# A change to a kernel

A Trainium2 kernel in Tile for eight cores. Each change is traced through the code before it is run; then its result is given, and at the end why.

## The inputs

From the reference program:

~~~python
kernel_name = 'mk_hybrid_d1_jaxref_r4_a27b57'
~~~

The reference program's inputs, by name, type and shape, before any split over the cores:

~~~text
L0_attn_a_x: bfloat16 [8, 512, 256]
L0_attn_a_Wq: bfloat16 [256, 256]
L0_attn_a_Wkv: bfloat16 [256, 256]
L0_attn_a_Wo: bfloat16 [256, 256]
L0_attn_a_bo: bfloat16 [256]
L0_attn_a_Wo0: bfloat16 [256, 256]
L0_attn_a_bo0: bfloat16 [256]
L0_attn_b_Wr: bfloat16 [256, 256]
L0_attn_b_Wk: bfloat16 [256, 256]
L0_attn_b_Wv: bfloat16 [256, 256]
L0_attn_b_Wg: bfloat16 [256, 256]
L0_attn_b_Wt: bfloat16 [256, 256]
L0_attn_b_Wa: bfloat16 [256, 256]
L0_attn_b_Wb: bfloat16 [256, 256]
L0_attn_b_Wo: bfloat16 [256, 256]
L0_attn_b_conv_w: bfloat16 [256, 1, 4]
L0_attn_b_base_decay: bfloat16 [256]
L0_attn_b_ln_weight: bfloat16 [256]
L0_ffn_w_up: bfloat16 [1024, 256]
L0_ffn_w_down: bfloat16 [256, 1024]
~~~

## The kernel

This version passes the check below.

~~~python
import numpy as np
import ml_dtypes
import concourse.bass as bass
from concourse import mybir
from concourse.kernels.custom_comms.mesh import tile_mesh_allgather_device
A = mybir.AluOpType
F = mybir.ActivationFunctionType
X = mybir.AxisListType.X
f32 = mybir.dt.float32
bf = mybir.dt.bfloat16
u16 = mybir.dt.uint16
NEG = 1.0e30
HTOL, HMAX = 0.5e5, 573.0
RHO0 = 28584.0
GROUPS = (0, 16, 30, 42, 50, 54)
def input_shard_spec():
    return {"L0_attn_a_x": (("core_a", "core_b", "hbm"), None, None)}
def bcast(ap, n, axis):
    a = ap.unsqueeze(axis)
    shape = list(a.shape)
    shape[axis] = n
    return a.to_broadcast(shape)
def _consts():
    p = np.arange(128)
    same = (p[:, None] // 16 == p[None, :] // 16).astype(np.float32)
    ident = np.eye(128, dtype=np.float32)
    ext = np.zeros((128, 16, 128), np.float32)
    for i in range(16):
        ext[:, i, :] = same * (p[None, :] % 16 == i)
    inv_freq = 1.0 / 10000.0 ** (np.arange(0, 16, 2, dtype=np.float32) / 16)
    fr = np.arange(512, dtype=np.float32)[None, :] * inv_freq[(p % 16) % 8][:, None]
    q, k = np.arange(64)[:, None], np.arange(128)[None, :]
    m0 = np.where(k > q, NEG, 0.0)
    m1 = np.where(k - 64 > q, NEG, 0.0)
    masks = np.zeros((128, 2, 4, 128), np.float32)
    masks[:64, 0] = m0[:, None, :]
    masks[:64, 1] = m1[:, None, :]
    irep = np.zeros((128, 128), np.float32)
    irep[:64] = np.tile(np.eye(64), (1, 2))
    eps = np.float32(1e-5)
    ehi = np.float32(ml_dtypes.bfloat16(eps))
    hm = -0.25 * (p[:, None] // 16 == np.arange(8)[None, :]).astype(np.float32)
    b16 = lambda z: np.ascontiguousarray(z.reshape(128, -1)).astype(ml_dtypes.bfloat16)
    first = b16(np.concatenate([ident, irep, masks.reshape(128, -1)], 1))
    late = b16(np.concatenate([-same, same / 16, ident * ehi, ident * (eps - ehi), np.ones((128, 128)), ext.reshape(128, -1)], 1))
    rot = np.concatenate([np.cos(fr), np.sin(fr), hm], 1).astype(np.float32)
    return first, late, rot
def kernel(tc, ins, outs):
    nc = tc.nc
    W = {k.replace("L0_", ""): v[:] for k, v in ins.items()}
    out = outs[0]
    first_np, late_np, rot_np = _consts()
    first_d = nc.inline_tensor(first_np, name="c_first")
    late_d = nc.inline_tensor(late_np, name="c_late")
    rot_d = nc.inline_tensor(rot_np, name="c_rot")
    from contextlib import ExitStack, nullcontext
    from types import SimpleNamespace
    with ExitStack() as top:
        cp = top.enter_context(tc.sbuf_pool(name="cp", bufs=1))
        sm = top.enter_context(tc.sbuf_pool(name="sm", bufs=2))
        early = ExitStack()
        ep = early.enter_context(tc.sbuf_pool(name="ep", bufs=1))
        xr = ep.tile([128, 4, 256], bf, name="xr")
        nc.sync.dma_start(out=xr[:], in_=W["attn_a_x"][0].rearrange("(a p) d -> p a d", p=128))
        wq = ep.tile([128, 2, 2, 256], bf, name="wq")
        nc.sync.dma_start(out=wq[:, 1], in_=W["attn_a_Wkv"].rearrange("(a p) d -> p a d", p=128))
        nc.sync.dma_start(out=wq[:, 0], in_=W["attn_a_Wq"].rearrange("(a p) d -> p a d", p=128))
        cf = cp.tile([128, 256], bf, name="cf")
        nc.sync.dma_start(out=cf[:], in_=first_d[:, 0:256])
        mk = ep.tile([64, 1024], bf, name="mk")
        nc.sync.dma_start(out=mk[:], in_=first_d[0:64, 256:1280])
        rot = ep.tile([128, rot_np.shape[1]], f32, name="rot")
        nc.sync.dma_start(out=rot[:], in_=rot_d[:, :])
        cl = cp.tile([128, late_np.shape[1]], bf, name="cl")
        tu = ep.tile([128, 2, 1024], bf, name="tu")
        td = ep.tile([128, 8, 256], bf, name="td")
        wbT = cp.tile([128, 8, 2, 256], bf, name="wbT")
        nc.sync.dma_start_transpose(out=tu[:], in_=W["ffn_w_up"])
        nc.sync.dma_start_transpose(out=td[:], in_=W["ffn_w_down"])
        nc.sync.dma_start(out=cl[:], in_=late_d[:, :])
        for j, nm in enumerate(("Wb", "Wa", "Wv", "Wk", "Wt", "Wr", "Wg", "Wo")):
            nc.sync.dma_start_transpose(out=wbT[:, j], in_=W["attn_b_" + nm])
        wo = ep.tile([128, 2, 2, 256], bf, name="wo")
        for j, nm in enumerate(("attn_a_Wo0", "attn_a_Wo")):
            v = W[nm].rearrange("(a r d) o -> a d r o", r=2, d=16)
            for a in range(8):
                nc.sync.dma_start(out=wo[a * 16:(a + 1) * 16, j], in_=v[a])
        bo = ep.tile([1, 2, 256], bf, name="bo")
        nc.gpsimd.dma_start(out=bo[:, 0], in_=W["attn_a_bo0"].unsqueeze(0))
        nc.gpsimd.dma_start(out=bo[:, 1], in_=W["attn_a_bo"].unsqueeze(0))
        cw = cp.tile([128, 2, 4], bf, name="cw")
        nc.sync.dma_start(out=cw[:], in_=W["attn_b_conv_w"].rearrange("(a p) o k -> p a (o k)", p=128))
        bd = cp.tile([128, 2], bf, name="bd")
        nc.sync.dma_start(out=bd[:], in_=W["attn_b_base_decay"].rearrange("(a p) -> p a", p=128))
        lnw = ep.tile([128, 256], bf, name="lnw")
        nc.sync.dma_start(out=lnw[:], in_=W["attn_b_ln_weight"].unsqueeze(0).to_broadcast([128, 256]))
        ident = cf[:, 0:128]
        irep = cf[0:64, 128:256]
        masks = mk[:].rearrange("p (m k) -> p m k", m=2)
        nblk, blk16, eI, eI2, ones = (cl[:, k * 128:(k + 1) * 128] for k in range(5))
        ext = cl[:, 640:640 + 2048].rearrange("p (i m) -> p i m", i=16)
        cos, sin, hm = rot[:, 0:512], rot[:, 512:1024], rot[:, 1024:1032]
        epst = cp.tile([128, 4], f32, name="epst")
        nc.vector.memset(epst[:, 0:1], 1e-5)
        nc.vector.memset(epst[:, 1:2], 1e-30)
        EPS5, TINY = epst[:, 0:1], epst[:, 1:2]
        trans = SimpleNamespace(ins=None)
        def transposes(ps_pool, dst, srcs, eng):
            n = len(srcs)
            pt = ps_pool.tile([128, 512], bf, name="pt")
            for k, s in enumerate(srcs):
                trans.ins = nc.tensor.transpose(pt[:, k * 128:(k + 1) * 128], s, ident).ins
            src = pt[:, 0:n * 128]
            if len(dst.shape) == 3:
                src = src.rearrange("p (a b) -> p a b", a=dst.shape[1])
            if eng == "v":
                trans.copy = nc.vector.tensor_copy(out=dst, in_=src)
            else:
                nc.scalar.copy(out=dst, in_=src)
        def stats_of(xin):
            mv = sm.tile([128, 4, 2], f32, name="mv")
            st = sm.tile([128, 4, 6], f32, name="st")
            def tile_stats(t, what):
                if "B" in what:
                    nc.vector.bn_stats(out=st[:, t], in_=xin[:, t])
                if "G" in what:
                    nc.vector.bn_aggr(out=mv[:, t], in_=st[:, t])
            return mv, tile_stats
        def stats(xin):
            mv, f = stats_of(xin)
            for t in range(4):
                f(t, "BG")
            return mv
        def normalize(pool, xin, mv, r, nm):
            xn = pool.tile([128, 4, 256], bf, name=nm)
            for t in range(4):
                nc.vector.tensor_scalar(out=xn[:, t], in0=xin[:, t], scalar1=mv[:, t, 0:1], scalar2=r[:, t:t + 1], op0=A.subtract, op1=A.mult)
            return xn
        def to_T(pool, ps_pool, xn, nm):
            xT = pool.tile([128, 2, 512], bf, name=nm)
            for a in range(2):
                transposes(ps_pool, xT[:, a], [xn[:, t, a * 128:(a + 1) * 128] for t in range(4)], "v" if a else "s")
            return xT
        x1 = ep.tile([128, 4, 256], f32, name="x1")
        x2 = cp.tile([128, 4, 256], f32, name="x2")
        x3 = x2
        mine = cp.tile([128, 4, 256], bf, name="mine")
        wuT = cp.tile([128, 2, 1024], bf, name="wuT")
        wdT = cp.tile([128, 8, 256], bf, name="wdT")
        with ExitStack() as es:
            ap = es.enter_context(tc.sbuf_pool(name="ap", bufs=1))
            aw = es.enter_context(tc.sbuf_pool(name="aw", bufs=6))
            ps = es.enter_context(tc.psum_pool(name="ps", bufs=2))
            pss = es.enter_context(tc.psum_pool(name="pss", bufs=4))
            pso = es.enter_context(tc.psum_pool(name="pso", bufs=2))
            mv = stats(xr)
            r = sm.tile([128, 4], f32, name="lnr")
            nc.scalar.activation(out=r[:], in_=mv[:, :, 1], func=F.Sqrt, bias=EPS5)
            nc.vector.reciprocal(out=r[:], in_=r[:])
            xn = normalize(ap, xr, mv, r, "xna")
            xT = to_T(ap, ps, xn, "xTa")
            wrot = ap.tile([128, 2, 2, 256], bf, name="wrot")
            wv = wq[:].rearrange("p m a (h f d) -> p (m a h) f d", f=2, d=8)
            rv = wrot[:].rearrange("p m a (h f d) -> p (m a h) f d", f=2, d=8)
            nc.vector.tensor_scalar(out=rv[:, :, 0], in0=wv[:, :, 1], scalar1=-1.0, scalar2=None, op0=A.mult)
            nc.vector.tensor_copy(out=rv[:, :, 1], in_=wv[:, :, 0])
            qk = []
            for m in (1, 0):
                dst = ap.tile([128, 2, 512], bf, name=f"qk{m}")
                for g in range(2):
                    tt = []
                    for wsrc, tab in ((wq, cos), (wrot, sin)):
                        p_ = pss.tile([128, 512], f32, name="s_ps")
                        for a in range(2):
                            nc.tensor.matmul(p_[:], wsrc[:, m, a, g * 128:(g + 1) * 128], xT[:, a], start=(a == 0), stop=(a == 1))
                        t_ = aw.tile([128, 512], bf, name="rt")
                        nc.vector.tensor_tensor(out=t_[:], in0=p_[:], in1=tab, op=A.mult)
                        tt.append(t_)
                    (nc.vector if g else nc.gpsimd).tensor_tensor(out=dst[:, g], in0=tt[0][:], in1=tt[1][:], op=A.add)
                qk.append(dst)
            kT, qT = qk
            qbd = ap.tile([128, 2, 8, 8, 64], bf, name="qbd")
            for g in range(2):
                for h in range(8):
                    src = qT[:, g].rearrange("p (s q) -> p s q", s=8)
                    if h % 3 == 2:
                        nc.scalar.activation(out=qbd[:, g, :, h, :], in_=src, func=F.Copy, scale=hm[:, h:h + 1])
                    else:
                        nc.vector.tensor_scalar(out=qbd[:, g, :, h, :], in0=src, scalar1=hm[:, h:h + 1], scalar2=None, op0=A.mult)
            onef = ap.tile([128, 128], f32, name="onef")
            nc.gpsimd.memset(onef[:], 1.0)
            for nm, src, dst_ in (("u", tu, wuT), ("d", td, wdT)):
                fl, dst = src[:].rearrange("p a b -> p (a b)"), dst_[:].rearrange("p a b -> p (a b)")
                ac = ap.tile([128, 1], f32, name="ac" + nm)
                nc.scalar.activation(out=dst, in_=fl, func=F.Abs, accum_out=ac[:])
                p_ = pss.tile([128, 512], f32, name="s_ps")
                nc.tensor.matmul(p_[:, 0:1], onef[:], ac[:], start=True, stop=True)
                th = ap.tile([128, 2], f32, name="th" + nm)
                nc.vector.tensor_scalar(out=th[:, 0:1], in0=p_[:, 0:1], scalar1=0.5 / (1024 * 256), scalar2=None, op0=A.mult)
                nc.vector.tensor_scalar(out=th[:, 1:2], in0=p_[:, 0:1], scalar1=-0.5 / (1024 * 256), scalar2=None, op0=A.mult)
                lt = ap.tile([128, 2048], bf, name="lt" + nm)
                nc.gpsimd.tensor_scalar(out=lt[:], in0=fl, scalar1=th[:, 1:2], scalar2=None, op0=A.is_lt)
                nc.gpsimd.tensor_scalar(out=dst, in0=fl, scalar1=th[:, 0:1], scalar2=None, op0=A.is_gt)
                nc.gpsimd.tensor_tensor(out=dst, in0=dst, in1=lt[:], op=A.subtract)
            V = ap.tile([128, 7, 2, 4, 33], bf, name="V")
            nc.gpsimd.memset(V[:, :, :, :, 32:33], 1.0)
            for g in range(2):
                for v0, n in ((0, 4), (4, 3)):
                    pt = ps.tile([128, 512], bf, name="pt")
                    for k in range(n):
                        lo = k * 128 + (64 if v0 else 0)
                        nc.tensor.transpose(pt[:, k * 128:(k + 1) * 128], kT[:, g, lo:lo + 128], ident)
                    for k in range(n):
                        src = pt[:, k * 128:(k + 1) * 128].rearrange("p (a b) -> p a b", a=4)
                        (nc.scalar.copy if v0 else nc.vector.tensor_copy)(out=V[:, v0 + k, g, :, 0:32], in_=src)
            oT = ap.tile([128, 2, 512], bf, name="oTa")
            one_row = cl[0:1, 512:640]
            sps, mxs, Ps, ops = {}, {}, {}, {}
            def window(s):
                if s == 0:
                    return 0, 0, 0, 0
                return (64 * (s - 1), (s - 1) // 2, 1, 64) if s % 2 else (64 * (s - 1), 4 + (s - 2) // 2, 1, 64)
            def scores(i):
                s, g = divmod(i, 2)
                w0, vi, mi, c0 = window(s)
                t_ = pss.tile([128, 512], f32, name="s_ps")
                s_ps = sps[i] = t_[:].rearrange("p (a b) -> p a b", a=4)
                nc.tensor.matmul(s_ps[:, :, c0:128], irep, masks[:, mi].rearrange("p (a k) -> p a k", a=4)[:, :, c0:128], start=True, stop=False, skip_group_check=True)
                for hp in range(4):
                    nc.tensor.matmul(s_ps[:, hp], qbd[:, g, s, 2 * hp:2 * hp + 2, :].rearrange("p a b -> p (a b)"), kT[:, g, w0:w0 + 128], start=False, stop=(hp == 3), skip_group_check=True)
            def row_max(i):
                m_ = aw.tile([128, 4], f32, name="mx")
                mxs[i] = m_[:]
                nc.vector.tensor_reduce(out=mxs[i], in_=sps[i], op=A.min, axis=X)
            def exps(i):
                Ps[i] = aw.tile([128, 4, 128], bf, name="P")
                for hp in range(4):
                    nc.scalar.activation(out=Ps[i][:, hp], in_=sps[i][:, hp], func=F.Exp, scale=-1.0, bias=mxs[i][:, hp:hp + 1])
            def p_trans(i):
                PT = aw.tile([128, 512], bf, name="PT")
                transposes(ps, PT[:], [Ps[i][:, hp] for hp in range(4)], "v")
                Ps[i] = PT
            def attend(i):
                s, g = divmod(i, 2)
                if g == 0:
                    ops[s] = pso.tile([128, 8, 33], f32, name="o_ps")
                for hp in range(4):
                    nc.tensor.matmul(ops[s][:, 4 * g + hp], Ps[i][:, hp * 128:(hp + 1) * 128], V[:, window(s)[1], g, hp], start=(hp == 0 and g == 0), stop=(hp == 3 and g == 1), skip_group_check=True)
            def scale_out(s):
                rs = aw.tile([128, 8], f32, name="rs")
                nc.vector.reciprocal(out=rs[:], in_=ops[s][:, :, 32])
                O = aw.tile([128, 8, 16], bf, name="O")
                for par in range(2):
                    pr = slice(par * 64, par * 64 + 64)
                    nc.vector.tensor_tensor(out=O[pr], in0=ops[s][pr, :, par * 16:par * 16 + 16], in1=bcast(rs[pr], 16, 2), op=A.mult)
                return O
            def o_trans(s, O):
                transposes(ps, oT[:, :, s * 64:(s + 1) * 64], [O[:].rearrange("p a b -> p (a b)")], "s")
            def project(t):
                p_ = pss.tile([128, 512], f32, name="s_ps")
                spans = ((0, 64, 0), (64, 128, 1)) if t == 0 else ((0, 128, 1),)
                for lo, hi, j in spans:
                    for par in range(2):
                        nc.tensor.matmul(p_[lo:hi, 0:256], oT[:, par, t * 128 + lo:t * 128 + hi], wo[:, j, par], start=(par == 0), stop=False)
                    nc.tensor.matmul(p_[lo:hi, 0:256], one_row[:, lo:hi], bo[:, j], start=False, stop=True)
                return p_
            def residual(t, p_):
                nc.vector.tensor_tensor(out=x1[:, t], in0=p_[:, 0:256], in1=xr[:, t], op=A.add)
            E_ = mybir.EngineType
            with tc.manual_schedule(engines={E_.PE, E_.DVE, E_.Activation}):
                scores(0)
                scores(1)
                row_max(0)
                exps(0)
                pend = None
                for i in range(19):
                    if i + 2 < 16:
                        scores(i + 2)
                    if i + 1 < 16:
                        row_max(i + 1)
                        exps(i + 1)
                    if i < 16:
                        p_trans(i)
                    if pend is not None:
                        residual(*pend)
                        pend = None
                    if 1 <= i <= 16:
                        attend(i - 1)
                    if i >= 2 and i % 2 == 0 and (i - 2) // 2 < 8:
                        O = scale_out((i - 2) // 2)
                    if i >= 3 and i % 2 == 1 and (i - 3) // 2 < 8:
                        o_trans((i - 3) // 2, O)
                    if i >= 6 and (i - 6) % 4 == 0:
                        t = (i - 6) // 4
                        pend = (t, project(t))
                residual(*pend) if pend else residual(3, project(3))
        wol = cp.tile([128, 2, 512], bf, name="wol")
        nc.gpsimd.tensor_copy(out=wol[:, :, 0:256], in_=wbT[:, 7])
        nc.gpsimd.tensor_tensor(out=wol[:, :, 256:512], in0=wbT[:, 7], in1=bcast(lnw[:], 2, 1), op=A.mult)
        def warm_pe(pool, n, nm="pp"):
            p_ = pool.tile([128, 512], f32, name=nm)
            for _ in range(n):
                nc.tensor.matmul(p_[:], ident, ext[:, 0:4].rearrange("p a b -> p (a b)"), start=True, stop=True)
        def preload(func, src):
            d = sm.tile([128, 1], f32, name="dummy")
            nc.scalar.activation(out=d[:], in_=src[:, 0:1], func=func, scale=0.0)
        def ffn(xin, xout, tag, after=None, wps=None, mv0=None):
            with ExitStack() as es:
                fp = es.enter_context(tc.sbuf_pool(name="fp" + tag, bufs=1))
                fw = es.enter_context(tc.sbuf_pool(name="fw" + tag, bufs=3))
                ps = es.enter_context(tc.psum_pool(name="fps" + tag, bufs=2))
                psu = es.enter_context(tc.psum_pool(name="fpu" + tag, bufs=3))
                pso = es.enter_context(tc.psum_pool(name="fpo" + tag, bufs=1))
                if after:
                    with tc.issue_after(after.ins):
                        warm_pe(wps, 20, "fpw")
                else:
                    warm_pe(psu, 6)
                mv = mv0 or stats(xin)
                l = sm.tile([128, 4], f32, name="lnl")
                nc.scalar.activation(out=l[:], in_=mv[:, :, 1], func=F.Sqrt)
                vr = sm.tile([128, 4], f32, name="vr")
                nc.scalar.activation(out=vr[:], in_=mv[:, :, 1], func=F.Sqrt, bias=EPS5)
                r = sm.tile([128, 4], f32, name="ffr")
                preload(F.Gelu, vr)
                nc.vector.scalar_tensor_tensor(out=r[:], in0=vr[:], scalar=1e-8, in1=l[:], op0=A.mult, op1=A.add)
                nc.vector.reciprocal(out=r[:], in_=r[:])
                xn = normalize(fp, xin, mv, r, "xnf")
                xT = to_T(fp, ps, xn, "xTf")
                if after:
                    mid = trans.copy
                    with tc.issue_after(trans.ins):
                        warm_pe(wps, 3, "fpw")
                hT = fp.tile([128, 8, 512], bf, name="hT")
                ssq = pso.tile([128, 4], f32, name="ssq")
                for f in range(8):
                    p_ = psu.tile([128, 512], f32, name="pp")
                    for a in range(2):
                        nc.tensor.matmul(p_[:], wuT[:, a, f * 128:(f + 1) * 128], xT[:, a], start=(a == 0), stop=(a == 1))
                    nc.scalar.activation(out=hT[:, f], in_=p_[:], func=F.Gelu)
                    h2 = fw.tile([128, 512], bf, name="h2")
                    nc.vector.tensor_tensor(out=h2[:], in0=hT[:, f], in1=hT[:, f], op=A.mult)
                    for t in range(4):
                        nc.tensor.matmul(ssq[:, t:t + 1], h2[:, t * 128:(t + 1) * 128], ones[:, 0:1], start=(f == 0 and t == 0), stop=(f == 7 and t == 3), skip_group_check=True)
                sc = sm.tile([128, 4], f32, name="fsc")
                nc.scalar.activation(out=sc[:], in_=ssq[:], func=F.Sqrt, scale=1.0 / 1024)
                nc.vector.tensor_scalar(out=sc[:], in0=sc[:], scalar1=1e-8, scalar2=None, op0=A.add)
                nc.vector.reciprocal(out=sc[:], in_=sc[:])
                omv, ostat = (None, None) if after else stats_of(xout)
                with tc.manual_schedule(engines={mybir.EngineType.DVE}):
                    for t in range(4):
                        p_ = psu.tile([128, 512], f32, name="pp")
                        for f in range(8):
                            nc.tensor.matmul(p_[:, 0:256], hT[:, f, t * 128:(t + 1) * 128], wdT[:, f], start=(f == 0), stop=(f == 7))
                        nc.vector.scalar_tensor_tensor(out=xout[:, t], in0=p_[:, 0:256], scalar=sc[:, t:t + 1], in1=xin[:, t], op0=A.mult, op1=A.add)
                        for w in ("", "B0 B1", "G0 G1 B2", "G2 B3 G3")[t].split() if not after else ():
                            ostat(int(w[1]), w[0])
                return mid if after else omv
        mv2 = ffn(x1, x2, "1")
        early.close()
        L, WU, S = 58, 48, 8
        T = L + WU
        CHUNKS = (0, 10, 24, 58)
        KV0, UNITS = 10, ((10, 14, 4), (14, 24, 2), (24, 36, 1), (36, 47, 1), (47, 58, 1))
        SPANS = list(zip(CHUNKS, CHUNKS[1:]))
        C = 2 * S
        with ExitStack() as es:
            bp = es.enter_context(tc.sbuf_pool(name="bp", bufs=1))
            KK = bp.tile([128, L, 9, 2], bf, name="KK")
            BB = bp.tile([128, L, 9, 2], bf, name="BB")
            rT = bp.tile([128, 2, 512], bf, name="rT")
            gT = bp.tile([128, 2, 512], bf, name="gT")
            vL = bp.tile([128, L, 9, 2], bf, name="vL")
            KV = [bp.tile([128, 16, hi - lo, 18], bf, name=f"KV{lo}") for lo, hi in SPANS]
            WR = [bp.tile([128, 16, hi - lo, 18], bf, name=f"WR{lo}") for lo, hi in SPANS]
            xg = bp.tile([128, 4, 256], f32, name="xg")
            kd = [[nc.dram_tensor(f"kd{q}_{lo}", [128, hi - lo, 18], bf) for lo, hi in SPANS] for q in range(2)]
            with ExitStack() as e2:
                pp = e2.enter_context(tc.sbuf_pool(name="pp", bufs=1))
                kL = bp.tile([128, L, 9, 2], bf, name="kL")
                wL = bp.tile([128, L, 9, 2], bf, name="wL")
                for t_ in (kL, vL, wL):
                    nc.gpsimd.memset(t_[:, WU:L, 8, :], 0.0)
                pw = e2.enter_context(tc.sbuf_pool(name="pw", bufs=2))
                ps = e2.enter_context(tc.psum_pool(name="bps", bufs=4))
                warm_pe(ps, 9)
                mv = mv2
                r = sm.tile([128, 4], f32, name="bR")
                nc.scalar.activation(out=r[:], in_=mv[:, :, 1], func=F.Sqrt, bias=EPS5)
                preload(F.Exp, r)
                ri = sm.tile([128, 4], f32, name="bRi")
                nc.vector.reciprocal(out=ri[:], in_=r[:])
                xn = normalize(pp, x2, mv, ri, "xnb")
                xT = pp.tile([128, 2, 515], bf, name="xTb")
                nc.vector.memset(xT[:, :, 0:3], 0.0)
                for a in range(2):
                    transposes(ps, xT[:, a, 3:515], [xn[:, t, a * 128:(a + 1) * 128] for t in range(4)], "v" if a else "s")
                def proj(j, g):
                    p_ = ps.tile([128, 512], f32, name="pp")
                    for a in range(2):
                        nc.tensor.matmul(p_[:], wbT[:, j, a, g * 128:(g + 1) * 128], xT[:, a, 3:515], start=(a == 0), stop=(a == 1))
                    return p_
                def perm(ap_, dst, g):
                    nt = 8 * L
                    yield ap_[:, 0:nt].rearrange("p (s l) -> p l s", l=L), dst[:, :, 0:8, g], lambda o: o[:, 0:nt].rearrange("p (s l) -> p l s", l=L)
                    yield ap_[:, nt:512], dst[:, 0:512 - nt, 8, g], lambda o: o[:, nt:512]
                nbd = pp.tile([128, 2], f32, name="nbd")
                nc.gpsimd.tensor_scalar(out=nbd[:], in0=bd[:], scalar1=-1.0, scalar2=None, op0=A.mult)
                for g in range(2):
                    p_ = proj(3, g)
                    for src, dst, _ in perm(p_[:], kL, g):
                        (nc.vector.tensor_copy if g else nc.scalar.copy)(out=dst, in_=src)
                zs = []
                for g in range(2):
                    p_ = proj(4, g)
                    z = pw.tile([128, 512], f32, name="z")
                    nc.vector.tensor_scalar(out=z[:], in0=p_[:], scalar1=30.0, scalar2=None, op0=A.min)
                    nc.scalar.activation(out=z[:], in_=z[:], func=F.Exp)
                    nc.scalar.activation(out=z[:], in_=z[:], func=F.Exp, scale=-1.0, bias=nbd[:, g:g + 1])
                    zs.append(z)
                for g in range(2):
                    for src, dst, _ in perm(zs[g][:], wL, g):
                        nc.vector.tensor_scalar(out=dst, in0=src, scalar1=0.01, scalar2=0.99, op0=A.max, op1=A.min)
                for g in range(2):
                    p_ = proj(2, g)
                    for src, dst, _ in perm(p_[:], vL, g):
                        nc.vector.tensor_copy(out=dst, in_=src)
                def store(k, q):
                    lo, hi = SPANS[q]
                    nc.sync.dma_start(out=kd[k][q][:, :, :], in_=(kL, wL)[k][:, lo:hi].rearrange("p l s g -> p l (s g)"))
                def repeat(k, q, heads):
                    for h in heads:
                        src = bcast(kd[k][q][h * 16:(h + 1) * 16, :, :].rearrange("i l c -> (i l c)"), 16, 0)
                        nc.sync.dma_start(out=(KV, WR)[k][q][h * 16:(h + 1) * 16].rearrange("p i l c -> p (i l c)"), in_=src)
                with tc.manual_schedule(engines={mybir.EngineType.SP}):
                    store(0, 0)
                    repeat(0, 0, range(3))
                    store(1, 0)
                    repeat(0, 0, range(3, 8))
                    repeat(1, 0, range(8))
                    for q in range(1, len(SPANS)):
                        for k in range(2):
                            store(k, q)
                    for q in range(1, len(SPANS)):
                        for k in range(2):
                            repeat(k, q, range(8))
                for g in range(2):
                    p_ = proj(0, g)
                    kf = pw.tile([128, 512], f32, name="kf")
                    nc.scalar.copy(out=kf[:], in_=p_[:])
                    for src, dst, _ in perm(kf[:], KK, g):
                        nc.gpsimd.tensor_copy(out=dst, in_=src)
                    p2 = proj(1, g)
                    for src, dst, v_ in perm(p2[:], BB, g):
                        nc.vector.tensor_tensor(out=dst, in0=src, in1=v_(kf[:]), op=A.mult)
                    for j, dst in ((5, rT), (6, gT)):
                        p_ = proj(j, g)
                        th = pw.tile([128, 512], f32, name="th")
                        nc.scalar.activation(out=th[:], in_=p_[:], func=F.Tanh, scale=0.5)
                        nc.gpsimd.tensor_scalar(out=dst[:, g], in0=th[:], scalar1=0.5, scalar2=0.5, op0=A.mult, op1=A.add)
                preload(F.Sqrt, th)
                dg = pp.tile([128, 2, 4, 128], bf, name="dg")
                cs = pp.tile([128, 2, 4], f32, name="cs")
                nc.vector.tensor_scalar(out=cs[:], in0=cw[:], scalar1=0.1, scalar2=None, op0=A.mult)
                for a in range(2):
                    for k in range(4):
                        nc.gpsimd.tensor_scalar(out=dg[:, a, k], in0=ident, scalar1=cs[:, a, k:k + 1], scalar2=None, op0=A.mult)
                for t in range(4):
                    p_ = ps.tile([128, 512], f32, name="pp")
                    for a in range(2):
                        for k in range(4):
                            nc.tensor.matmul(p_[:, a * 128:(a + 1) * 128], xT[:, a, t * 128 + k:t * 128 + k + 128], dg[:, a, k], start=(k == 0), stop=(k == 3))
                    nc.vector.tensor_tensor(out=xg[:, t], in0=p_[:, 0:256], in1=xn[:, t], op=A.add)
            oT = bp.tile([128, 2, 512], bf, name="oTb")
            keep = bp.tile([128, 6, 16, C], bf, name="keep")
            env = SimpleNamespace()
            E_ = mybir.EngineType
            ENGINES = {E_.PE, E_.DVE, E_.Activation, E_.Pool}
            def scan_pools(es_, tag, first):
                env.hp = es_.enter_context(tc.sbuf_pool(name="hp" + tag, bufs=1))
                env.hr = es_.enter_context(tc.sbuf_pool(name="hr" + tag, bufs=2))
                env.sw = es_.enter_context(tc.sbuf_pool(name="sw" + tag, bufs=3))
                env.s1 = es_.enter_context(tc.sbuf_pool(name="sc" + tag, bufs=1))
                env.sx = es_.enter_context(tc.sbuf_pool(name="sx" + tag, bufs=2))
                pp_ = es_.enter_context(tc.psum_pool(name="sp" + tag, bufs=1))
                if first:
                    env.H0 = env.hp.tile([128, 2, WU, 16, 8], bf, name="H0")
                env.Pt = [pp_.tile([128, 16, 8], f32, name=f"P{x}") for x in range(2)]
                env.Ut = [pp_.tile([128, 16, 8], f32, name=f"U{x}") for x in range(2)]
                env.Qt = [pp_.tile([128, 2, 16, 8], f32, name=f"Q{x}") for x in range(2)]
                env.xt = [pp_.tile([128, 2, 256], f32, name=f"xt{k}") for k in range(2)]
            def kv_unit(lo, hi, i, n):
                q = max(k for k in range(len(SPANS)) if CHUNKS[k] <= lo)
                v = KV[q][:, i:i + n, lo - CHUNKS[q]:hi - CHUNKS[q]].rearrange("p i l c -> p i (l c)")
                nc.vector.tensor_tensor(out=v, in0=v, in1=bcast(vL[:, lo:hi].rearrange("p l s g -> p (l s g)"), n, 1), op=A.mult)
            def col(tiles, x, tau):
                q, l = divmod(tau, L)
                k = max(k for k in range(len(SPANS)) if CHUNKS[k] <= l)
                return tiles[k][:, :, l - CHUNKS[k], 2 * q + 8 * x:2 * q + 8 * x + 8]
            def colb(tile_, x, tau):
                q, l = divmod(tau, L)
                return bcast(tile_[:, l].rearrange("p s g -> p (s g)")[:, 2 * q + 8 * x:2 * q + 8 * x + 8], 16, 1)
            def extract(Hu, Hd, n, parts, piece):
                def sums(xt, k, i):
                    rhs = (Hu, Hd)[k](i)
                    o_ = xt[:, k, 0:n]
                    if len(rhs.shape) == 4:
                        o_ = o_.rearrange("p (a l c) -> p a l c", a=2, c=8)
                    else:
                        o_ = o_.rearrange("p (l c) -> p l c", c=2)
                    nc.tensor.matmul(o_, ext[:, i], rhs, start=(i == 0), stop=(i == 15), skip_group_check=True)
                def tiles(xt):
                    of = env.hp.tile([128, 256], f32, name="of")
                    rd = env.hp.tile([128, 256], f32, name="rd")
                    for k in range(0, n, piece):
                        yield
                        e = min(n, k + piece)
                        nc.vector.reciprocal(out=rd[:, k:e], in_=xt[:, 1, k:e])
                    for k in range(0, n, 128):
                        yield
                        e = min(n, k + 128)
                        nc.vector.scalar_tensor_tensor(out=of[:, k:e], in0=xt[:, 0, k:e], scalar=16e-5, in1=rd[:, k:e], op0=A.mult, op1=A.mult)
                    for src, dst, rr in parts(of[:, 0:n]):
                        yield
                        nc.vector.tensor_tensor(out=dst, in0=src, in1=rr, op=A.mult)
                return [(k, i) for k in range(2) for i in range(16)], sums, tiles, n
            def gates(xt):
                for g in range(2):
                    for k in range(0, 512, 128):
                        yield
                        nc.vector.tensor_tensor(out=rT[:, g, k:k + 128], in0=rT[:, g, k:k + 128], in1=gT[:, g, k:k + 128], op=A.mult)
                for t in range(4):
                    yield
                    nc.vector.tensor_tensor(out=xg[:, t], in0=xg[:, t], in1=x2[:, t], op=A.add)
            def parts0(of):
                for g in range(2):
                    yield of.rearrange("p (l g) -> p g l", g=2)[:, g], oT[:, g, 0:WU], rT[:, g, 0:WU]
            def parts1(k, n):
                def f(of):
                    for g in range(2):
                        v = lambda t_: t_[:, g, WU:512].rearrange("p (a s l) -> p a s l", a=2, l=L)[:, :, :, k:k + n]
                        o = of.rearrange("p (a l s g) -> p g a s l", a=2, s=4, g=2)[:, g]
                        yield o, v(oT), v(rT)
                return f
            class Side:
                def __init__(self):
                    self.jobs, self.count = [], 0
                def add(self, sums, fn, dve, n):
                    xt = env.xt[self.count % 2]
                    self.count += 1
                    gen = dve(xt)
                    next(gen)
                    self.jobs.append(SimpleNamespace(pe=list(sums), fn=fn, xt=xt, dve=gen, n=n))
                def pe(self):
                    for j in self.jobs[:2]:
                        if j.pe:
                            k = min(len(j.pe), 512 // j.n)
                            for _ in range(k):
                                j.fn(j.xt, *j.pe.pop(0))
                            return k
                    return 0
                def dve(self):
                    if self.jobs and not self.jobs[0].pe:
                        if next(self.jobs[0].dve, self) is self:
                            self.jobs.pop(0)
                def finish(self):
                    while self.jobs:
                        while self.pe():
                            pass
                        self.dve()
            class Stream:
                def __init__(self, x, u, ed):
                    self.x, self.u, self.ed = x, u, ed
                    self.dprev = None
                def t(self, nm, dt=bf):
                    pool = env.sw if nm in ("u", "ed", "sr") else env.s1 if nm in ("rho", "wr", "kv", "bb", "edr") else env.sx
                    return pool.tile([128, 16, 8], dt, name=f"{nm}{self.x}")[:]
            def run(t0, t1, ust, edst, first):
                side, hist = Side(), {}
                if first:
                    side.add([], None, gates, 0)
                todo = [(lo, hi, i, n) for lo, hi, n in UNITS for i in range(0, 16, n)] if first else []
                st = [Stream(x, ust[x], edst[x]) for x in range(2)]
                def ring(k, x, tau):
                    g = max(k_ for k_ in range(len(GROUPS)) if GROUPS[k_] <= tau - WU)
                    if g not in hist:
                        n = (GROUPS + (L,))[g + 1] - GROUPS[g]
                        pool, z_, n = (env.hr, "", 16) if n > 8 else (env.hp, str(g), n)
                        hist[g] = [pool.tile([128, 2, n, 16, 8], bf, name=nm + z_) for nm in ("HU", "HD")]
                    return hist[g][k][:, x, tau - WU - GROUPS[g]]
                def place(k, s_, tau, nm):
                    if tau >= WU:
                        return ring(k, s_.x, tau)
                    if first and s_.x == 0:
                        return env.H0[:, k, tau]
                    return s_.t(nm)
                def rescale(tau):
                    return tau % 4 == 3 and tau - 2 > t0
                def kv_at(s_, tau):
                    return s_.kv if rescale(tau) else col(KV, s_.x, tau)
                def half(X, tau, Y, ytau):
                    go = X is not None and tau < t1
                    while go and todo and todo[0][0] <= tau + 2:
                        kv_unit(*todo.pop(0))
                    fin = Y is not None and ytau < t1
                    if X is not None:
                        sq = X.t("sq")
                        fresh = tau > t0
                        if fresh:
                            X.u = place(0, X, tau, "u")
                        nc.scalar.activation(out=sq, in_=env.Ut[X.x][:] if fresh else X.u, func=F.Square)
                        if fresh:
                            nc.scalar.copy(out=X.u, in_=env.Ut[X.x][:])
                    if fin:
                        U = env.Ut[Y.x]
                        nc.tensor.matmul(U[:], ident, Y.z, start=True, stop=False)
                    if Y is not None:
                        Dp = env.Qt[Y.x][:, 1]
                        nc.tensor.matmul(Dp, ident, Y.ed, start=True, stop=False, skip_group_check=True)
                        nc.tensor.matmul(Dp, ident, Y.sr, start=False, stop=True, skip_group_check=True)
                        edo = place(1, Y, ytau, "ed")
                        nc.scalar.activation(out=edo, in_=Dp, func=F.Copy, scale=1e-5)
                        Y.ed = edo
                    if fin:
                        nc.tensor.matmul(U[:], ident, Y.ws, start=False, stop=False)
                    if X is not None:
                        Q = env.Qt[X.x][:, 0]
                        nc.tensor.matmul(Q, blk16, sq, start=True, stop=True, skip_group_check=True)
                        X.sr = X.t("sr")
                        nc.scalar.activation(out=X.sr, in_=Q, func=F.Sqrt)
                    if fin:
                        dk = Y.t("dk")
                        nc.vector.tensor_tensor(out=dk, in0=Y.sr, in1=kv_at(Y, ytau + 1), op=A.mult)
                        pb = Y.t("pb")
                        nc.vector.tensor_tensor(out=pb, in0=env.Pt[Y.x][:], in1=Y.bb if rescale(ytau + 1) else colb(BB, Y.x, ytau + 1), op=A.mult)
                        nc.tensor.matmul(U[:], ident, dk, start=False, stop=False)
                        nc.tensor.matmul(U[:], ident, pb, start=False, stop=True)
                    if go:
                        m = X.t("m")
                        nc.vector.tensor_tensor(out=m, in0=X.u, in1=colb(KK, X.x, tau + 1), op=A.mult)
                        nc.tensor.matmul(env.Pt[X.x][:], nblk, m, start=True, stop=True)
                    busy = go and rescale(tau + 3)
                    if busy:
                        rt = X.t("rho", u16)
                        nc.vector.tensor_scalar(out=rt, in0=X.ed.bitcast(u16), scalar1=-1.0, scalar2=RHO0, op0=A.mult, op1=A.add)
                        X.rho = rt.bitcast(bf)
                    if fin and rescale(ytau + 3):
                        Y.wr = Y.t("wr")
                        nc.vector.tensor_tensor(out=Y.wr, in0=Y.rho, in1=col(WR, Y.x, ytau + 3), op=A.mult)
                    if go and rescale(tau + 2):
                        X.kv = X.t("kv")
                        nc.vector.tensor_tensor(out=X.kv, in0=X.rho, in1=col(KV, X.x, tau + 2), op=A.mult)
                    if go and rescale(tau + 1):
                        X.bb = X.t("bb")
                        nc.vector.tensor_tensor(out=X.bb, in0=X.rho, in1=colb(BB, X.x, tau + 1), op=A.mult)
                    if fin and rescale(ytau + 1):
                        Y.ed = Y.t("edr")
                        nc.vector.tensor_tensor(out=Y.ed, in0=edo, in1=Y.rho, op=A.mult)
                    if todo and not busy and tau >= 4:
                        kv_unit(*todo.pop(0))
                    elif not busy:
                        side.dve()
                    if go:
                        X.ws = X.t("ws")
                        nc.gpsimd.tensor_tensor(out=X.ws, in0=X.u, in1=X.wr if rescale(tau + 1) else col(WR, X.x, tau + 1), op=A.mult)
                    for Z, ztau in ((X, tau), (Y, ytau + 1 if Y else 0)):
                        if Z is not None and ztau < t1 and (Z is Y or ztau == t0):
                            Z.z = Z.t("z")
                            nc.gpsimd.tensor_tensor(out=Z.z, in0=Z.ed, in1=kv_at(Z, ztau + 1), op=A.mult)
                    side.pe()
                    if X is not None and (tau == t1 or (first and tau == WU - 1)):
                        o = 0 if tau < t1 else 3
                        for j, t_ in enumerate((X.u, X.ed)):
                            (nc.gpsimd.tensor_copy if o else (nc.scalar.copy, nc.vector.tensor_copy)[j])(out=keep[:, o + j, :, 8 * X.x:8 * X.x + 8], in_=t_)
                    if Y is not None:
                        if (first and ytau == WU - 1) or ytau == t1:
                            nc.gpsimd.tensor_copy(out=keep[:, 2 if ytau < t1 else 5, :, 8 * Y.x:8 * Y.x + 8], in_=edo)
                    if Y is not None and Y.x == 1:
                        if first and ytau == WU - 1:
                            side.add(*extract(lambda i: env.H0[:, 0, :, i, 0:2], lambda i: env.H0[:, 1, :, i, 0:2], 2 * WU, parts0, 16))
                        for k, (lo, hi) in enumerate(zip(GROUPS, GROUPS[1:] + (L,))):
                            if ytau - WU == hi - 1:
                                hu, hd = hist[k]
                                n = hi - lo
                                side.add(*extract(lambda i, hu=hu, n=n: hu[:, :, 0:n, i, :], lambda i, hd=hd, n=n: hd[:, :, 0:n, i, :], 16 * n, parts1(lo, n), 16 if n > 12 else 28))
                if first:
                    for _ in range(12):
                        nc.tensor.matmul(env.xt[0][:].rearrange("p a b -> p (a b)"), ident, ext[:, 0:4].rearrange("p a b -> p (a b)"), start=True, stop=True)
                for tau in range(t0, t1 + 1):
                    half(st[0], tau, st[1] if tau > t0 else None, tau - 1)
                    half(st[1], tau, st[0], tau)
                half(None, t1, st[1], t1)
                side.finish()
            def handoff_flag(eng):
                ck = bp.tile([128, 3, 16, C - 2], f32, name="ck")
                lo, hi = keep[:, :, :, 0:C - 2], keep[:, :, :, 2:C]
                tt = lambda o, a, b, op: eng.tensor_tensor(out=ck[:, o], in0=a, in1=b, op=op)
                tt(0, hi[:, 0], lo[:, 5], A.mult)
                tt(1, lo[:, 3], hi[:, 2], A.mult)
                tt(2, hi[:, 2], lo[:, 5], A.mult)
                tt(0, ck[:, 0], ck[:, 1], A.subtract)
                eng.tensor_scalar(out=ck[:, 2], in0=ck[:, 2], scalar1=HTOL, scalar2=None, op0=A.mult)
                tt(2, ck[:, 2], ck[:, 2], A.mult)
                tt(1, ck[:, 0], ck[:, 0], A.mult)
                return ck
            def handoff_count(ck, tag, ps_):
                nc.vector.tensor_tensor(out=ck[:, 1], in0=ck[:, 1], in1=ck[:, 2], op=A.is_gt)
                fl = bp.tile([128, 2], f32, name="fl")
                nc.vector.tensor_reduce(out=fl[:, 0:1], in_=ck[:, 1].rearrange("p i c -> p (i c)"), op=A.add, axis=X)
                nc.vector.tensor_reduce(out=ck[:, 0, :, 0:2], in_=ck[:, 1].rearrange("p i (s g) -> p i g s", g=2), op=A.add, axis=X)
                nc.vector.tensor_reduce(out=fl[:, 1:2], in_=ck[:, 0, :, 0:2], op=A.max, axis=mybir.AxisListType.XY)
                nc.vector.tensor_scalar(out=fl[:, 1:2], in0=fl[:, 1:2], scalar1=2.5, scalar2=1e5, op0=A.is_gt, op1=A.mult)
                fb = bp.tile([128, 1], bf, name="fb")
                nc.vector.tensor_tensor(out=fb[:], in0=fl[:, 0:1], in1=fl[:, 1:2], op=A.add)
                p_ = ps_.tile([128, 1], f32, name="fp" + tag)
                nc.tensor.matmul(p_[:], ones, fb[:], start=True, stop=True)
                fi = bp.tile([1, 1], mybir.dt.int32, name="fi" + tag)
                nc.vector.tensor_scalar(out=fi[:], in0=p_[0:1, 0:1], scalar1=HMAX, scalar2=None, op0=A.is_gt)
                return fi
            def load_flag(fi):
                return nc.values_load(fi[0:1, 0:1], min_val=0, max_val=1)
            def redo():
                fu = env.hp.tile([128, 2, 2, 16, 8], bf, name="fu")
                for k in range(2):
                    nc.vector.tensor_copy(out=keep[:, k, :, 2:C], in_=keep[:, 3 + k, :, 0:C - 2])
                    for x in range(2):
                        nc.vector.tensor_copy(out=fu[:, k, x], in_=keep[:, k, :, 8 * x:8 * x + 8])
                nc.vector.tensor_copy(out=keep[:, 2, :, 2:C], in_=keep[:, 5, :, 0:C - 2])
                with tc.manual_schedule(engines=ENGINES):
                    run(WU - 1, T - 1, (fu[:, 0, 0], fu[:, 0, 1]), (fu[:, 1, 0], fu[:, 1, 1]), False)
            def output(tag, wps):
                with ExitStack() as e2:
                    pw = e2.enter_context(tc.sbuf_pool(name="ow" + tag, bufs=4))
                    ps = e2.enter_context(tc.psum_pool(name="ops" + tag, bufs=4))
                    mv, stat = stats_of(x3)
                    pt, st_ = [], []
                    for t in range(4):
                        p_ = ps.tile([128, 512], f32, name="pp")
                        for g in range(2):
                            last = nc.tensor.matmul(p_[:], oT[:, g, t * 128:(t + 1) * 128], wol[:, g], start=(g == 0), stop=(g == 1))
                        jk = pw.tile([128, 256], f32, name="jk")
                        ss = pw.tile([128, 1], f32, name="ss")
                        nc.scalar.activation(out=jk[:], in_=p_[:, 0:256], func=F.Square, accum_out=ss[:])
                        nc.scalar.activation(out=ss[:], in_=ss[:], func=F.Sqrt, scale=1.0 / 256)
                        pt.append(p_)
                        st_.append(ss)
                    def step(w, t):
                        if w == "a":
                            nc.vector.tensor_scalar(out=st_[t][:], in0=st_[t][:], scalar1=1e-6, scalar2=None, op0=A.add)
                        elif w == "r":
                            nc.vector.reciprocal(out=st_[t][:], in_=st_[t][:])
                        elif w == "S":
                            nc.vector.scalar_tensor_tensor(out=x3[:, t], in0=pt[t][:, 256:512], scalar=st_[t][:], in1=xg[:, t], op0=A.mult, op1=A.add)
                        else:
                            stat(t, w)
                    with tc.manual_schedule(engines={mybir.EngineType.DVE}):
                        for w in "a0 r0 a1 S0 r1 a2 S1 B0 r2 a3 S2 B1 G0 r3 S3 B2 G1 B3 G2 G3".split():
                            step(w[0], int(w[1]))
                done = ffn(x3, mine, tag, last, wps, mv)
                return done
            with ExitStack() as e2:
                scan_pools(e2, "a", True)
                with tc.high_priority():
                    kv_unit(0, KV0, 0, 16)
                ed0 = env.hp.tile([128, 16, 8], bf, name="ed0")
                nc.vector.memset(ed0[:], 1e-5)
                nc.vector.tensor_copy(out=env.H0[:, 0, 0], in_=col(KV, 0, 0))
                with tc.manual_schedule(engines=ENGINES):
                    run(0, T - 1, (env.H0[:, 0, 0], col(KV, 1, 0)), (ed0[:], ed0[:]), True)
            lp = es.enter_context(tc.sbuf_pool(name="lp", bufs=1))
            every = lp.tile([128, 8, 1024], bf, name="every")
            group = dict(replica_groups=[list(range(8))], shared_outs=[every[:]], sems=2)
            with tc.collective(**group) as cc:
                with ExitStack() as e2:
                    fps = e2.enter_context(tc.psum_pool(name="fga", bufs=1))
                    ck = handoff_flag(nc.gpsimd)
                    mid = output("2", fps)
                    with tc.high_priority(), tc.issue_after(mid.ins):
                        fi = handoff_count(ck, "a", fps)
                with tc.If(load_flag(fi) > 0, preferred_fallthrough_block=False):
                    with ExitStack() as e2:
                        scan_pools(e2, "b", False)
                        redo()
                    with ExitStack() as e2:
                        fps = e2.enter_context(tc.psum_pool(name="fgb", bufs=1))
                        fi2 = handoff_count(handoff_flag(nc.vector), "b", fps)
                    with tc.If(load_flag(fi2) > 0):
                        with tc.For_i(0, S - 2, 1):
                            with ExitStack() as e2:
                                scan_pools(e2, "c", False)
                                redo()
                    with ExitStack() as e2:
                        output("3", e2.enter_context(tc.psum_pool(name="fgw", bufs=1)))
                for k, sem in enumerate(cc.sems):
                    part = slice(512 * k, 512 * (k + 1))
                    cc.remote_dma_broadcast_einops(every[:, :, part], mine[:, 2 * k:2 * k + 2].rearrange("p a b -> p (a b)"), remote_sem=sem, repeat="R p f -> S p R f")
                for k, sem in enumerate(cc.sems):
                    cc.wait_inc(sem, 16, acquire=[every[:, :, 512 * k:512 * (k + 1)]])
                    for b in range(8):
                        (nc.sync, nc.scalar)[b % 2].dma_start(out=out[b, 256 * k:256 * (k + 1)].rearrange("(a p) d -> p a d", p=128), in_=every[:, b, 512 * k:512 * (k + 1)].rearrange("p (a d) -> p a d", a=2))
~~~

## The check

Each version is built for the chip and then run in the instruction-level simulator with its race detector on. The run must end, and the outputs must be finite and agree with the reference within bounds. A version can fail by a data race, a semaphore race, a deadlock, NaN or inf, wrong values, a read of memory that it has not written, or a refusal by the build. The simulator fills memory that was never written with NaN and refuses most reads of bytes that still belong to an earlier tile. Tile gives a tile its slot at its first write; tiles of one tag take their slots in the order in which the code first writes them, while other ready work may be reordered; a deadlock over slots is found when the kernel is built.

## Change 1, to the kernel above

~~~diff
--- before.py
+++ after.py
@@ -1,6 +1,7 @@
 import numpy as np
 import ml_dtypes
 import concourse.bass as bass
+from concourse.libnrt import PhysicalAddress, get_dma_mask_from_physical, logical_to_physical_core_id
 from concourse import mybir
 from concourse.kernels.custom_comms.mesh import tile_mesh_allgather_device
 A = mybir.AluOpType
@@ -769,7 +770,7 @@
                     run(0, T - 1, (env.H0[:, 0, 0], col(KV, 1, 0)), (ed0[:], ed0[:]), True)
             lp = es.enter_context(tc.sbuf_pool(name="lp", bufs=1))
             every = lp.tile([128, 8, 1024], bf, name="every")
-            group = dict(replica_groups=[list(range(8))], shared_outs=[every[:]], sems=2)
+            group = dict(replica_groups=[list(range(8))], shared_outs=[every[:]], sems=1)
             with tc.collective(**group) as cc:
                 with ExitStack() as e2:
                     fps = e2.enter_context(tc.psum_pool(name="fga", bufs=1))
@@ -791,10 +792,18 @@
                                 redo()
                     with ExitStack() as e2:
                         output("3", e2.enter_context(tc.psum_pool(name="fgw", bufs=1)))
-                for k, sem in enumerate(cc.sems):
-                    part = slice(512 * k, 512 * (k + 1))
-                    cc.remote_dma_broadcast_einops(every[:, :, part], mine[:, 2 * k:2 * k + 2].rearrange("p a b -> p (a b)"), remote_sem=sem, repeat="R p f -> S p R f")
-                for k, sem in enumerate(cc.sems):
-                    cc.wait_inc(sem, 16, acquire=[every[:, :, 512 * k:512 * (k + 1)]])
-                    for b in range(8):
-                        (nc.sync, nc.scalar)[b % 2].dma_start(out=out[b, 256 * k:256 * (k + 1)].rearrange("(a p) d -> p a d", p=128), in_=every[:, b, 512 * k:512 * (k + 1)].rearrange("p (a d) -> p a d", a=2))
+                (arrived,) = cc.sems
+                flat = mine[:].rearrange("p a b -> p (a b)")
+                for arm in tc.SwitchCoreId([mybir.EngineType.Pool]):
+                    rank = arm.logical % 8
+                    chip = [logical_to_physical_core_id(arm.logical - rank + r, arm.node_id_4, trn_type="TRN2") for r in range(8)]
+                    if rank:
+                        to = PhysicalAddress.from_phys(chip[0])
+                        cc.remote_dma(every[:, rank], flat, remote_sem=arrived, pid=to.pnc, routing_id=to.rid, dma_engine_mask=get_dma_mask_from_physical(chip[rank], chip[0]))
+                    else:
+                        count = sum(bin(get_dma_mask_from_physical(c, chip[0])).count("1") for c in chip[1:])
+                        cc.wait_entry_barrier(synchronizes=[every[:]])
+                        cc.wait_inc(arrived, count, acquire=[every[:]])
+                for b in range(8):
+                    src = flat if b == 0 else every[:, b]
+                    (nc.sync, nc.scalar)[b % 2].dma_start(out=out[b].rearrange("(a p) d -> p a d", p=128), in_=src.rearrange("p (a d) -> p a d", a=4))
~~~

### Trace

1. The diff, hunk by hunk.
 - Hunk 1 imports `PhysicalAddress`, `get_dma_mask_from_physical` and `logical_to_physical_core_id`. It touches no memory.
 - Hunk 2 changes `sems=2` to `sems=1`. The shared tile `every`, [128, 8, 1024] bf16, stays.
 - Hunk 3 removes two broadcasts of `mine` halves, two waits for 16 and sixteen half-size output DMAs.
 - Hunk 3 adds a Pool switch on the core id. Ranks 1 to 7 send `flat` to `every[:, rank]` of `chip[0]`. Rank 0 waits for the entry barrier and for `count` on `arrived`.
 - After the switch come eight output DMAs on SP and ACT. `b == 0` reads `flat` and the others read `every[:, b]`.

2. Shapes. `mine` is [128, 4, 256], so `flat` is [128, 1024]. `every[:, rank]` is also [128, 1024]. `src.rearrange("p (a d) -> p a d", a=4)` gives [128, 4, 256]. `out[b].rearrange("(a p) d -> p a d", p=128)` on 512 rows gives [128, 4, 256] too. The element order matches the removed form, where half k held tiles 2k and 2k+1. The shapes agree at b = 0, 3 and 7.

3. Space. No tile is added. `every` remains 8 * 1024 * 2 = 16384 bytes per partition, so no sum is needed.

4. Unpacking. `(arrived,) = cc.sems` needs exactly one element, and `sems=1` supplies one. No second semaphore is left waiting, since both old waits are gone.

5. Addresses. For logical 5, `rank` is 5 and `arm.logical - rank + r` runs 0 to 7. `chip[5]` is the sender and `chip[0]` the target. For logical 0, the same list has the root first. Sender r writes slot r only, so slots 1 to 7 of the root are disjoint and slot 0 of the root is not written.

6. Does the root wait for the right count? Each sender passes `get_dma_mask_from_physical(chip[rank], chip[0])`. The root sums the set bits of the same function over `chip[1:]`, with the same argument order. The Trainium skill, "DMA: Bandwidth & Descriptors", says that each participating engine's last descriptor is a strongly ordered +1, landing after that engine's data. One increment per mask bit matches the root's formula if `remote_dma` uses exactly the mask's engines. The body of `remote_dma` is not printed. The removed code waited for 16 over 8 senders, two per sender. The new code waits for a computed sum over 7 senders, which is consistent with excluding the local copy. No mismatch follows from the printed lines.

7. Could one sender's increments stand in for another's? The wait is for the whole sum, with one transfer per sender. It is met only when every engine of every sender has posted. It closes on `count = sum(... for c in chip[1:])`.

8. Could a sender write the root's `every` while its bytes still serve the scan? The root executes `cc.wait_entry_barrier(synchronizes=[every[:]])`. The senders do not name the barrier, and whether `remote_dma` carries it is not printed. The old broadcast did not name it either. This stays open and is not used for the verdict.

9. Source of the sends. `mine` is written by `output("2", fps)` through `xout[:, t]` for t = 0 to 3, or rewritten by `output("3", ...)` inside the If. Both precede the send in the traced code, and `flat` is a view of the same tile, so the dependency is on those writes.

10. Root output. At b = 0, `src` is `flat`, the root's own shard. At b = 1 it is `every[:, 1]`, filled by rank 1 and acquired by `cc.wait_inc(arrived, count, acquire=[every[:]])`. At b = 7 the same holds. The root's `out` is complete.

11. Output on rank 3. Its arm has only the `if rank:` branch, so it sends and does not wait. The loop `for b in range(8)` stands outside the switch, so rank 3 also issues it. At b = 1, the SP/ACT queues read rank 3's local `every[:, 1]`. Who wrote those bytes? Every sender builds `to = PhysicalAddress.from_phys(chip[0])`, so no transfer targets rank 3. No local instruction writes `every` either. The removed `remote_dma_broadcast_einops` was the only writer on that core. The same holds at b = 4 and b = 7, and on all ranks 1 to 7.

12. What do those bytes hold? `lp` is opened after the `scan_pools(e2, "a", True)` stack closes. That stack held `H0` of 2 * 48 * 16 * 8 * 2 = 24576 bytes among others. The 16384 bytes of `every` may therefore lie over released scan tiles, or over memory never written. In the first case the read is of another tile's data, in the second of NaN fill. Exact placement is not printed. Both are reads of contents the kernel never put under the name `every`.

13. Rank 3 at b = 0 reads `flat`, its own `mine`, and stores it to `out[0]`. The root's shard belongs there. That is a value error on each non-root core even apart from the unwritten reads. It would be seen only in a comparison of that core's output.

14. Could the check overlook ranks 1 to 7? `out` has no sharding in the printed lines, and a comparison limited to core 0 is possible. The reads of `every` still execute in the simulator on seven cores, where such a read of an earlier tile's bytes is refused regardless of comparison.

15. Weighing. The root path holds together in slots, shapes and count. On ranks 1 to 7, the DMAs of `every[:, 1]` to `every[:, 7]` read bytes with no writer on that core, on every schedule. This is met before any final comparison. The wrong `out[0]` comes later. The forecast is a refused read of unwritten or stale memory. A pass is left possible only if the reads are tolerated and core 0 alone is compared.

Verdict before the run: it reads memory that it has not written, or goes out of bounds (chance of passing: 23 in 100).

### Result

The version read memory that it had not written, or went out of bounds.

~~~text
concourse.bass_interp.WorkerFailure: Worker process crashed during simulation: 3 (exit code 1), 4 (exit code 1), 8 (exit code 1)
Worker 3 raised RuntimeError: Attempt to read data for sbuf tensor every_7441 (id: 2031) accessed memory that's potentially conflicting with
- H0_1313 (line 488, id: 170)
(The other workers' errors are in this exception's `raised`, and on stderr.)
~~~

## Trying a fix

Step 11 found this fault. Worker 3 reports a read of `every_7441` over bytes of `H0_1313`; no core but the root has a writer for `every`, yet all run `for b in range(8)` after the switch. The repair here confines those stores to the root's arm, on Pool, its one engine.

~~~diff
--- before.py
+++ after.py
@@ -805,5 +805,5 @@
                         cc.wait_entry_barrier(synchronizes=[every[:]])
                         cc.wait_inc(arrived, count, acquire=[every[:]])
-                for b in range(8):
-                    src = flat if b == 0 else every[:, b]
-                    (nc.sync, nc.scalar)[b % 2].dma_start(out=out[b].rearrange("(a p) d -> p a d", p=128), in_=src.rearrange("p (a d) -> p a d", a=4))
+                        for b in range(8):
+                            src = flat if b == 0 else every[:, b]
+                            nc.gpsimd.dma_start(out=out[b].rearrange("(a p) d -> p a d", p=128), in_=src.rearrange("p (a d) -> p a d", a=4))
~~~

Only the root then reads `every`, and its reads inside the arm wait for `count`; slot 0 is never read because `src` is `flat` there. No tile is added and the count is unchanged. The main risk is that ranks 1 to 7 now leave `out` unwritten: if their outputs are compared too, NaN shows. The body of `remote_dma`, with its barrier and increments, is a smaller risk. Chance of passing: 56 in 100.

The patched version passed the check.

The pass confirms that confining the stores to the root's arm cures the fault: no other core reads `every` or stores to `out`. Ranks 1 to 7 now leave `out` unwritten, so the comparison likely does not cover them. The patch gives up the change's split of the stores over SP and ACT, as all eight are issued from Pool. The body of `remote_dma` stays unprinted, and the patched version was not run on a chip.

## Why change 1 failed

The rule comes from the stated check: most reads of bytes that still belong to an earlier tile are refused, these included. Before the change, the broadcast gave every core all eight slots, and each core's reads waited for 16 on their own half.

Waiting alone could not replace it. `cc.wait_inc` in rank 0's arm is only a declaration, and at the join the other arms are padded to the largest count, which orders the reads but brings no data.

On a chip the failing version would store stale scan bytes on seven cores. Nothing printed lets those bytes reach rank 0's `out`, so for the result that is judged only the checker objects.

The trace in hindsight. Steps 11 and 12 hold and decided it; the message settles step 12's two cases in favour of an earlier tile's bytes. Steps 6 and 8 rest on the unprinted body of `remote_dma`; the patched version keeps those lines, so the simulator accepts both there, which settles nothing for a chip. Step 14 raised the possibility that the comparison covers core 0 alone, and the pass with `out` unwritten on ranks 1 to 7 makes that likely. The second fault, step 13's own shard in `out[0]` on non-root cores, is gone too, because those cores no longer issue the store.

To carry over. When a broadcast to all cores becomes a send to one root, check every read of the shared tile left outside the per-core switch: on the other cores it needs a writer of its own, and a padded wait count supplies none. If only the root is to have the result, its stores belong in the root's arm.
